# A change to a kernel

A Trainium2 kernel in Tile for eight cores. Each change is traced through the code before it is run; then its result is given, and at the end why.

## The reference

~~~python
import numpy as np
import jax
import jax.numpy as jnp
def _softmax(x, axis=-1):
    return jax.nn.softmax(x, axis=axis)
def _gelu(x):
    return jax.nn.gelu(x, approximate=True)
def _silu(x):
    return jax.nn.silu(x)
def _sigmoid(x):
    return jax.nn.sigmoid(x)
def _layernorm(x, axis=-1, eps=1e-05):
    m = jnp.mean(x, axis=axis, keepdims=True)
    v = jnp.var(x, axis=axis, keepdims=True)
    return (x - m) / jnp.sqrt(v + eps)
def _scatter_add(tgt, idx, src, axis=0):
    return tgt.at[idx].add(src)
def _segment_sum(src, seg, n):
    return jax.ops.segment_sum(src, seg, n)
kernel_name = 'mk_adj_resnorm_d4_adj_r2_fe28ea'
def setup_float32(seed: int=0):
    np.random.seed(seed)
    _w = jnp.asarray
    def _rec_inputs():
        import jax
        import jax.numpy as jnp
        _gk = jax.random.key(0)
        x = -0.0005207 + 1.001 * jax.random.normal(jax.random.fold_in(_gk, 1), (16, 512, 64), jnp.float32)
        _w = (1.0 + jnp.arange(512, dtype=jnp.float32)) ** (-0.5)
        _w = _w / _w.mean()
        _pij = jnp.clip(0.03125 * _w[:, None] * _w[None, :], 0.0, 1.0)
        _a = jax.random.uniform(jax.random.fold_in(_gk, 2), (16, 512, 512)) < _pij
        _a = jnp.logical_or(_a, jnp.eye(512, dtype=bool))
        _af = _a.astype(jnp.float32)
        _af = _af * jax.random.uniform(jax.random.fold_in(_gk, 3), (16, 512, 512), jnp.float32, 0.05, 1)
        adj = _af
        return (x, adj)
    x, adj = _rec_inputs()
    def _L0_gnn_setup():
        import jax, jax.numpy as jnp
        import numpy as np
        key = jax.random.key(0)
        k1, k2 = jax.random.split(key)
        B, N, D = (8, 2048, 64)
        x = jax.random.normal(k1, (B, N, D), dtype=jnp.float32)
        A = jax.random.uniform(k2, (B, N, N), dtype=jnp.float32)
        return {'x': x, 'A': A}
    _L0_gnn_all = _L0_gnn_setup()
    _L0_gnn_in = {k: v for k, v in _L0_gnn_all.items() if k in ()}
    del _L0_gnn_all
    def _L1_gnn_setup():
        import jax, jax.numpy as jnp
        import numpy as np
        B, N, F_IN, F_OUT = (32, 1024, 64, 64)
        key = jax.random.key(0)
        k1, k2, k3 = jax.random.split(key, 3)
        vertices = jax.random.normal(k1, (B, N, F_IN), dtype=jnp.float32)
        g_mat = jax.random.uniform(k2, (B, N, N), dtype=jnp.float32)
        W = jax.random.normal(k3, (F_OUT, F_IN), dtype=jnp.float32) * (1.0 / np.sqrt(F_IN))
        return {'vertices': vertices, 'g_mat': g_mat, 'W': W}
    _L1_gnn_all = _L1_gnn_setup()
    _L1_gnn_in = {k: v for k, v in _L1_gnn_all.items() if k in ('W',)}
    del _L1_gnn_all
    def _L2_gnn_setup():
        import jax, jax.numpy as jnp
        import numpy as np
        K_ORDERS = 4
        def _cheb_forward(inputs, graph, weight, bias):
            B, N, C = inputs.shape
            eye = jnp.eye(N, dtype=graph.dtype)
            d = jnp.sum(graph, axis=-1) ** (-0.5)
            L = eye[None] - d[:, :, None] * graph * d[:, None, :]
            polys = [jnp.broadcast_to(eye, (B, N, N)), L]
            for _ in range(2, K_ORDERS):
                polys.append(2.0 * jnp.matmul(L, polys[-1]) - polys[-2])
            mul_L = jnp.stack(polys[:K_ORDERS], axis=0)
            prop = jnp.einsum('kbnm,bmc->kbnc', mul_L, inputs)
            out = jnp.einsum('kbnc,kcd->bnd', prop, weight[:, 0])
            return out + bias
        key = jax.random.key(0)
        k1, k2, k3 = jax.random.split(key, 3)
        B, N, C, D = (8, 512, 64, 64)
        inputs = jax.random.normal(k1, (B, N, C), dtype=jnp.float32)
        graph = jax.random.uniform(k2, (B, N, N), dtype=jnp.float32)
        weight = jax.random.normal(k3, (K_ORDERS, 1, C, D), dtype=jnp.float32) * (2.0 / (C + D)) ** 0.5
        bias = jnp.zeros((1, 1, D), dtype=jnp.float32)
        return {'inputs': inputs, 'graph': graph, 'weight': weight, 'bias': bias}
    _L2_gnn_all = _L2_gnn_setup()
    _L2_gnn_in = {k: v for k, v in _L2_gnn_all.items() if k in ('weight', 'bias')}
    del _L2_gnn_all
    def _L3_gnn_setup():
        import jax, jax.numpy as jnp
        import numpy as np
        B, L, F = (8, 2048, 64)
        key = jax.random.key(0)
        k1, k2, k3, k4 = jax.random.split(key, 4)
        text = jax.random.normal(k1, (B, L, F), dtype=jnp.float32)
        adj = jax.random.uniform(k2, (B, L, L), dtype=jnp.float32)
        weight = jax.random.normal(k3, (F, F), dtype=jnp.float32) * (1.0 / np.sqrt(F))
        bias = jax.random.normal(k4, (F,), dtype=jnp.float32) * 0.01
        return {'text': text, 'adj': adj, 'weight': weight, 'bias': bias}
    _L3_gnn_all = _L3_gnn_setup()
    _L3_gnn_in = {k: v for k, v in _L3_gnn_all.items() if k in ('weight', 'bias')}
    del _L3_gnn_all
    return {'x': x, 'adj': adj, 'L1_gnn_W': _L1_gnn_in['W'], 'L2_gnn_weight': _L2_gnn_in['weight'], 'L2_gnn_bias': _L2_gnn_in['bias'], 'L3_gnn_weight': _L3_gnn_in['weight'], 'L3_gnn_bias': _L3_gnn_in['bias']}
def reference_float32(x, adj, L1_gnn_W, L2_gnn_weight, L2_gnn_bias, L3_gnn_weight, L3_gnn_bias):
    import jax
    import jax.numpy as jnp
    def _L0_gnn_ref(x, A):
        import jax, jax.numpy as jnp
        import numpy as np
        deg = jnp.clip(jnp.sum(A, axis=2, keepdims=True), 1.0, None)
        A_norm = A / deg
        messages = jnp.matmul(A_norm, x)
        return messages
    def _L1_gnn_ref(vertices, g_mat, W):
        import jax, jax.numpy as jnp
        import numpy as np
        B, N, F_IN, F_OUT = (32, 1024, 64, 64)
        agg = jnp.einsum('bnm,bmf->bnf', g_mat, vertices)
        out = jnp.einsum('bnf,of->bno', agg, W)
        return out
    def _L2_gnn_ref(inputs, graph, weight, bias):
        import jax, jax.numpy as jnp
        import numpy as np
        K_ORDERS = 4
        def _cheb_forward(inputs, graph, weight, bias):
            B, N, C = inputs.shape
            eye = jnp.eye(N, dtype=graph.dtype)
            d = jnp.sum(graph, axis=-1) ** (-0.5)
            L = eye[None] - d[:, :, None] * graph * d[:, None, :]
            polys = [jnp.broadcast_to(eye, (B, N, N)), L]
            for _ in range(2, K_ORDERS):
                polys.append(2.0 * jnp.matmul(L, polys[-1]) - polys[-2])
            mul_L = jnp.stack(polys[:K_ORDERS], axis=0)
            prop = jnp.einsum('kbnm,bmc->kbnc', mul_L, inputs)
            out = jnp.einsum('kbnc,kcd->bnd', prop, weight[:, 0])
            return out + bias
        return _cheb_forward(inputs, graph, weight, bias)
    def _L3_gnn_ref(text, adj, weight, bias):
        import jax, jax.numpy as jnp
        import numpy as np
        B, L, F = (8, 2048, 64)
        hidden = jnp.einsum('blf,fo->blo', text, weight)
        out = jnp.einsum('bij,bjo->bio', adj, hidden)
        return out + bias
    x = _layernorm(x + _L0_gnn_ref(x, adj), axis=-1)
    x = _layernorm(x + _L1_gnn_ref(x, adj, L1_gnn_W), axis=-1)
    x = _layernorm(x + _L2_gnn_ref(x, adj, L2_gnn_weight, L2_gnn_bias), axis=-1)
    x = _layernorm(x + _L3_gnn_ref(x, adj, L3_gnn_weight, L3_gnn_bias), axis=-1)
    return x
_drawn_inputs = setup_float32
def setup_float32(seed=0):
    import zlib
    import numpy as np
    out = dict(_drawn_inputs(seed))
    spreads = {'L2_gnn_bias': (0.0, 0.1)}
    factors = {'L3_gnn_bias': 8.0}
    for name, (base, spread) in spreads.items():
        noise = np.random.default_rng([zlib.crc32(name.encode()), seed]).standard_normal(out[name].shape)
        drawn = base * np.exp(spread * noise) if base else spread * noise
        out[name] = jnp.asarray(drawn.astype(out[name].dtype))
    for name, factor in factors.items():
        out[name] = (out[name] * factor).astype(out[name].dtype)
    return out
def setup_inputs():
    return {k: jnp.asarray(v).astype(jnp.bfloat16) for k, v in setup_float32(0).items()}
def reference(**inputs):
    out = reference_float32(**{k: v.astype(jnp.float32) for k, v in inputs.items()})
    return jax.tree.map(lambda v: v.astype(jnp.bfloat16), out)
~~~

## The kernel

This version passes the check below. Lines that stand in the diff are not repeated here, as marked.

~~~python
# ... lines 1 to 7 stand in the diff
ALU = mybir.AluOpType
AX = mybir.AxisListType
# ... lines 10 to 261 stand in the diff
            nc.sync.dma_start(out=ov[b], in_=every[b][:])
~~~

## The check

Each version is built for the chip and then run in the instruction-level simulator with its race detector on. The run must end, and the outputs must be finite and agree with the reference within bounds. A version can fail by a data race, a semaphore race, a deadlock, NaN or inf, wrong values, a read of memory that it has not written, or a refusal by the build. The simulator fills memory that was never written with NaN and refuses most reads of bytes that still belong to an earlier tile. Tile gives a tile its slot at its first write; tiles of one tag take their slots in the order in which the code first writes them, while other ready work may be reordered; a deadlock over slots is found when the kernel is built. The race detector takes semaphore waits and drains, with what follows from them, as order. Queue order serves between TensorE's matmuls and transposes, except in the row-tile case below; on another engine it does not order a compute instruction's write after an earlier compute instruction's read, whatever the distance. It also counts as data races, when nothing orders them, two engines on one PSUM bank and 32-partition quadrant, reads included; two matmuls from different row tiles of one tiling mode into one bank and quadrant; and two Pool instructions in which different Q7 cores both read or both write the same 16 partitions, the cores being counted from each operand's start partition. A wait on an engine's compute instruction covers its earlier compute instructions. Most reads of SBUF or PSUM bytes last written under another tensor's name are refused, padding included.

## Change 1, to the kernel above

~~~diff
--- before.py
+++ after.py
@@ -1,7 +1,7 @@
+import itertools
 import concourse.tile as tile
 from concourse import bass, mybir
 from concourse.masks import make_identity
-import itertools
 BF = mybir.dt.bfloat16
 F32 = mybir.dt.float32
 ACTF = mybir.ActivationFunctionType
@@ -10,252 +10,347 @@
 SHARD = ("core_a", "core_b", "hbm")
 P = 128
 EPS = 1e-5
+CE = 8.0 * EPS ** 0.5
 def input_shard_spec():
     return {"x": (SHARD, None, None), "adj": (SHARD, None, None)}
 def bc(ap, n):
     return ap.unsqueeze(2).to_broadcast([ap.shape[0], ap.shape[1], n])
 def kernel(tc: tile.TileContext, ins: dict, outs: list) -> None:
     nc = tc.nc
-    cnt = itertools.count()
     x, adj = ins["x"], ins["adj"]
     out = outs[0]
+    cnt = itertools.count()
     with tc.tile_pool(name="sb", bufs=1) as sb, \
          tc.tile_pool(name="ps", bufs=1, space=bass.MemoryType.PSUM) as ps:
-        adjn = [sb.tile([P, 4, 512], BF, name=f"adjn{b}") for b in range(2)]
-        xn = sb.tile([P, 2, 256], BF, name="xn")
-        for b in range(2):
-            nc.sync.dma_start(out=adjn[b][:], in_=adj[b].rearrange("(p j) m -> p j m", j=4))
+        def pm(shape, dt=F32):
+            return ps.tile(shape, dt, tag="mm", bufs=8, name=f"pm{next(cnt)}")
+        def st(shape, dt, name):
+            return sb.tile(shape, dt, name=name)
+        xn = st([P, 2, 256], BF, "xn")
         nc.scalar.dma_start(out=xn[:], in_=x.rearrange("b (p j) c -> p b (j c)", j=4))
-        w1 = sb.tile([64, 64], BF, name="w1")
+        w1 = st([64, 64], BF, "w1")
         nc.scalar.dma_start(out=w1[:], in_=ins["L1_gnn_W"][:, :])
-        w2 = sb.tile([64, 4, 64], BF, name="w2")
+        adjn = [[st([P, 2, 512], BF, f"adjn{b}{h}") for h in range(2)] for b in range(2)]
+        for b in range(2):
+            av = adj[b].rearrange("(p j) m -> p j m", j=4)
+            for h in range(2):
+                nc.sync.dma_start(out=adjn[b][h][:], in_=av[:, 2 * h:2 * h + 2, :])
+        w2 = st([64, 4, 64], BF, "w2")
         nc.scalar.dma_start(out=w2[:], in_=ins["L2_gnn_weight"].rearrange("k o c d -> c (k o) d"))
-        w3 = sb.tile([64, 64], BF, name="w3")
+        w3 = st([64, 64], BF, "w3")
         nc.scalar.dma_start(out=w3[:], in_=ins["L3_gnn_weight"][:, :])
-        b2 = sb.tile([64, 1], BF, name="b2")
-        nc.gpsimd.dma_start(out=b2[:], in_=ins["L2_gnn_bias"].rearrange("a b d -> d (a b)"))
-        b3 = sb.tile([64, 1], BF, name="b3")
-        nc.gpsimd.dma_start(out=b3[:], in_=ins["L3_gnn_bias"].rearrange("(d o) -> d o", o=1))
-        ident = sb.tile([P, P], BF, name="ident")
+        b2 = st([64, 1], BF, "b2")
+        nc.scalar.dma_start(out=b2[:], in_=ins["L2_gnn_bias"].rearrange("a b d -> d (a b)"))
+        b3 = st([64, 1], BF, "b3")
+        nc.scalar.dma_start(out=b3[:], in_=ins["L3_gnn_bias"].rearrange("(d o) -> d o", o=1))
+        ones = st([P, 512], BF, "ones")
+        nc.vector.memset(ones[:], 1.0)
+        epst = st([P, 1], F32, "epst")
+        nc.vector.memset(epst[:], EPS)
+        warm = st([P, 1], F32, "warm")
+        nc.scalar.activation(warm[:], epst[:], ACTF.Sqrt)
+        junk = ps.tile([P, 512], F32, tag="mm", bufs=8, name="junk")
+        for _ in range(8):
+            nc.tensor.matmul(junk[:], lhsT=ones[:, :128], rhs=ones[:], start=True, stop=True)
+        ident = st([P, P], BF, "ident")
         make_identity(nc, ident[:])
-        cen = sb.tile([64, 64], BF, name="cen")
+        cen = st([64, 64], BF, "cen")
         nc.gpsimd.tensor_scalar(cen[:], ident[:64, :64], 1.0 / 64, None, op0=ALU.subtract)
-        ones = sb.tile([P, P], BF, name="ones")
-        nc.vector.memset(ones[:], 1.0)
-        epst = sb.tile([P, 1], F32, name="epst")
-        nc.vector.memset(epst[:], EPS)
-        warm = sb.tile([P, 1], F32, name="warm")
-        nc.scalar.activation(warm[:], epst[:], ACTF.Sqrt)
-        def pm(shape, dt=F32, tag="mm", bufs=4):
-            return ps.tile(shape, dt, tag=tag, bufs=bufs, name=f"pm{next(cnt)}")
-        r1w = sb.tile([64, 128], BF, name="r1w")
-        r3 = sb.tile([64, 128], BF, name="r3")
+        r1w = st([64, 128], BF, "r1w")
         t = pm([64, 64])
         nc.tensor.matmul(t[:], lhsT=w1[:], rhs=cen[:], start=True, stop=True)
-        w1p = sb.tile([64, 64], BF, name="w1p")
+        w1p = st([64, 64], BF, "w1p")
         nc.vector.tensor_copy(w1p[:], t[:])
+        nc.gpsimd.tensor_copy(r1w[:, 64:], cen[:])
         t = pm([64, 64])
         nc.tensor.matmul(t[:], lhsT=cen[:], rhs=w1p[:], start=True, stop=True)
-        nc.vector.tensor_copy(r1w[:, 64:], t[:])
-        nc.vector.tensor_copy(r1w[:, :64], cen[:])
-        t = pm([64, 64])
-        nc.tensor.matmul(t[:], lhsT=cen[:], rhs=w3[:], start=True, stop=True)
-        w3m = sb.tile([64, 1], F32, name="w3m")
-        nc.vector.tensor_reduce(w3m[:], t[:], axis=AX.X, op=ALU.add)
-        w3ms = sb.tile([64, 1], F32, name="w3ms")
-        nc.vector.tensor_scalar(w3ms[:], w3m[:], 1.0 / 64, None, op0=ALU.mult)
-        nc.vector.tensor_scalar(r3[:, 64:], t[:], w3ms[:, 0:1], None, op0=ALU.subtract)
-        nc.vector.tensor_copy(r3[:, :64], cen[:])
-        tb = ps.tile([64, 4, 64], BF, tag="tp", bufs=3, name="w2tp")
-        for k in range(4):
-            nc.tensor.transpose(tb[:, k, :], w2[:, k, :], ident[:64, :64])
-        w2t = sb.tile([64, 4, 64], BF, name="w2t")
-        nc.vector.tensor_copy(w2t[:], tb[:])
-        u = pm([64, 4, 128])
-        for k in range(4):
-            nc.tensor.matmul(u[:, k, :], lhsT=w2t[:, k, :], rhs=r3[:], start=True, stop=True)
-        us = sb.tile([64, 4, 128], F32, name="us")
-        nc.scalar.copy(us[:], u[:])
-        r3f = sb.tile([64, 128], F32, name="r3f")
-        nc.vector.tensor_copy(r3f[:], r3[:])
-        g = nc.vector
-        v0 = sb.tile([65, 128], BF, name="v0")
-        v0f = sb.tile([64, 128], F32, name="v0f")
-        g.tensor_tensor(v0f[:], us[:, 0, :], us[:, 1, :], op=ALU.add)
-        g.tensor_tensor(v0f[:], v0f[:], us[:, 2, :], op=ALU.add)
-        g.tensor_tensor(v0f[:], v0f[:], us[:, 3, :], op=ALU.add)
-        g.tensor_tensor(v0[:64, :], v0f[:], r3f[:], op=ALU.add)
-        v1f = sb.tile([64, 128], F32, name="v1f")
-        nc.vector.scalar_tensor_tensor(v1f[:], us[:, 2, :], -4.0, us[:, 1, :], op0=ALU.mult, op1=ALU.subtract)
-        nc.vector.scalar_tensor_tensor(v1f[:], us[:, 3, :], -9.0, v1f[:], op0=ALU.mult, op1=ALU.add)
-        v2f = sb.tile([64, 128], F32, name="v2f")
-        nc.vector.tensor_scalar(v2f[:], us[:, 3, :], 12.0, None, op0=ALU.mult)
-        nc.vector.scalar_tensor_tensor(v2f[:], us[:, 2, :], 2.0, v2f[:], op0=ALU.mult, op1=ALU.add)
-        v3 = sb.tile([64, 128], BF, name="v3")
-        nc.vector.tensor_scalar(v3[:], us[:, 3, :], -4.0, None, op0=ALU.mult)
-        vh, vl = [], []
-        for i, vf in enumerate((v1f, v2f)):
-            h = sb.tile([64, 128], BF, name=f"vh{i}")
-            nc.vector.tensor_copy(h[:], vf[:])
-            l = sb.tile([64, 128], BF, name=f"vl{i}")
-            nc.vector.tensor_tensor(l[:], vf[:], h[:], op=ALU.subtract)
-            vh.append(h)
-            vl.append(l)
-        t = pm([65, 128])
-        b2p = sb.tile([64, 65], BF, name="b2p")
-        nc.vector.memset(b2p[:], 0.0)
-        nc.vector.tensor_copy(b2p[:, 64:65], b2[:])
-        nc.tensor.matmul(t[:], lhsT=b2p[:], rhs=r3[:], start=True, stop=True)
-        nc.vector.tensor_copy(v0[64:65, :], t[64:65, :])
-        t = pm([1, 64])
-        nc.tensor.matmul(t[:], lhsT=b3[:], rhs=cen[:], start=True, stop=True)
-        b3r = sb.tile([1, 64], BF, name="b3r")
-        nc.vector.tensor_copy(b3r[:], t[:])
+        nc.vector.tensor_copy(r1w[:, :64], t[:])
         xh = []
         for b in range(2):
-            tb = ps.tile([64, 512], BF, tag="tp", bufs=3, name=f"xtp{b}")
+            tb = pm([64, 512], BF)
             for j in range(4):
                 nc.tensor.transpose(tb[:, j * 128:(j + 1) * 128], xn[:, b, j * 64:(j + 1) * 64], ident[:])
-            xt = sb.tile([64, 512], BF, name=f"xt{b}")
+            xt = st([64, 512], BF, f"xt{b}")
             nc.scalar.copy(xt[:], tb[:])
             t = pm([P, 4, 128])
             for j in range(4):
                 nc.tensor.matmul(t[:, j, :], lhsT=xt[:, j * 128:(j + 1) * 128], rhs=r1w[:], start=True, stop=True)
-            h = sb.tile([P, 4, 128], BF, name=f"xh{b}")
+            h = st([P, 4, 128], BF, f"xh{b}")
             nc.vector.tensor_copy(h[:], t[:])
             xh.append(h)
-        at = []
-        for b in range(2):
-            a = sb.tile([P, 4, 512], BF, name=f"at{b}")
-            for kk in range(2):
-                tb = ps.tile([P, 2, 512], BF, tag="tp", bufs=3, name=f"atp{b}{kk}")
-                for k2 in range(2):
-                    for j in range(4):
-                        nc.tensor.transpose(tb[:, k2, j * 128:(j + 1) * 128],
-                                            adjn[b][:, j, bass.DynSlice(kk * 2 + k2, 128, 4)], ident[:])
-                (nc.scalar.copy if kk else nc.vector.tensor_copy)(a[:, 2 * kk:2 * kk + 2, :], tb[:])
-            at.append(a)
-        def amul(psum, b, rhs_of_k, start_first=True, cols=64):
+        at = [st([P, 4, 512], BF, f"at{b}") for b in range(2)]
+        def transpose_adj(b, h):
+            tb = pm([P, 4, 256], BF)
+            for k in range(4):
+                for j in range(2):
+                    nc.tensor.transpose(tb[:, k, j * 128:(j + 1) * 128],
+                                        adjn[b][h][:, j, bass.DynSlice(k, 128, 4)], ident[:])
+            sl = slice(h * 256, h * 256 + 256)
+            nc.vector.tensor_copy(at[b][:, 0:3, sl], tb[:, 0:3, :])
+            nc.scalar.copy(at[b][:, 3:4, sl], tb[:, 3:4, :])
+        def blk(b, k, j):
+            return at[b][:, k, j * 128:(j + 1) * 128]
+        S = [dict() for _ in range(2)]
+        def degrees(b):
+            s = S[b]
+            dp = pm([P, 4])
             for j in range(4):
                 for k in range(4):
-                    nc.tensor.matmul(psum[:, j, :], lhsT=at[b][:, k, j * 128:(j + 1) * 128],
-                                     rhs=rhs_of_k(k), start=(start_first and k == 0), stop=(k == 3))
-        def lnscale(y, b, name, extra=None):
-            sq = sb.tile([P, 4, 64], F32, name=f"sq_{name}{b}")
-            nc.scalar.activation(sq[:], y, ACTF.Square)
-            ss = sb.tile([P, 4], F32, name=f"ss_{name}{b}")
-            nc.vector.tensor_reduce(ss[:], sq[:], axis=AX.X, op=ALU.add)
-            rt = sb.tile([P, 4], F32, name=f"rt_{name}{b}")
-            if extra is not None:
-                nc.vector.tensor_tensor(ss[:], ss[:], extra[:], op=ALU.add)
+                    nc.tensor.matmul(dp[:, j:j + 1], lhsT=blk(b, k, j), rhs=ones[:, 0:1], start=(k == 0), stop=(k == 3))
+            degc = st([P, 4], F32, f"degc{b}")
+            nc.vector.tensor_scalar(degc[:], dp[:], 1.0, None, op0=ALU.max)
+            xd = st([P, 4, 129], BF, f"xd{b}")
+            for j in range(4):
+                nc.vector.tensor_scalar(xd[:, j, 0:128], xh[b][:, j, :], degc[:, j:j + 1], None, op0=ALU.mult)
+            nc.vector.tensor_scalar(xd[:, :, 128], degc[:], CE, None, op0=ALU.mult)
+            s["xd"] = xd
+            deg = st([P, 4], F32, f"deg{b}")
+            nc.vector.tensor_copy(deg[:], dp[:])
+            rdeg = st([P, 4], F32, f"rdeg{b}")
+            nc.vector.reciprocal(rdeg[:], deg[:])
+            sd = st([P, 4], F32, f"sd{b}")
+            nc.scalar.activation(sd[:], deg[:], ACTF.Sqrt)
+            d = st([P, 4], F32, f"d{b}")
+            nc.gpsimd.tensor_tensor(d[:], sd[:], rdeg[:], op=ALU.mult)
+            s.update(deg=deg, rdeg=rdeg, sd=sd, d=d)
+        def halves(name, w):
+            return [pm([P, 2, w]) for _ in range(2)]
+        def amul(b, y, rhs, n, c0=0, pre=None, post=None):
+            first = {}
+            def mm(j, lhsT, r, stop):
+                h = j // 2
+                nc.tensor.matmul(y[h][:, j % 2, c0:c0 + n] if r.shape[1] == n else y[h][:, j % 2, 0:r.shape[1]],
+                                 lhsT=lhsT, rhs=r, start=first.setdefault(h, True), stop=stop,
+                                 skip_group_check=True)
+                first[h] = False
+            for j in range(4):
+                for l, r in (pre(j) if pre else []):
+                    mm(j, l, r, False)
+            for j in range(4):
+                for k in range(2):
+                    mm(j, blk(b, k, j), rhs(k), False)
+            for h in range(2):
+                for j in (2 * h, 2 * h + 1):
+                    for k in (2, 3):
+                        mm(j, blk(b, k, j), rhs(k), post is None and k == 3)
+                for j in (2 * h, 2 * h + 1):
+                    ps_ = post(j) if post else []
+                    for i, (l, r) in enumerate(ps_):
+                        mm(j, l, r, i == len(ps_) - 1)
+        def lnscale(b, name, h, cols, eps):
+            sq = st([P, 65], BF, f"sq_{name}{b}{h}")
+            ss = st([P, 2], F32, f"ss_{name}{b}{h}")
+            for j in range(2):
+                c = cols(j)
+                nc.scalar.activation(sq[:, :c.shape[1]], c, ACTF.Square, accum_out=ss[:, j:j + 1])
+            rt = st([P, 2], F32, f"rt_{name}{b}{h}")
+            if eps:
+                nc.scalar.activation(rt[:], ss[:], ACTF.Sqrt, scale=1.0 / 64, bias=epst[:])
+            else:
                 nc.scalar.activation(rt[:], ss[:], ACTF.Sqrt, scale=1.0 / 64)
-            else:
-                nc.scalar.activation(rt[:], ss[:], ACTF.Sqrt, scale=1.0 / 64, bias=epst[:])
-            s = sb.tile([P, 4], F32, name=f"s_{name}{b}")
+            s = st([P, 2], F32, f"s_{name}{b}{h}")
             nc.vector.reciprocal(s[:], rt[:])
             return s
-        every = [sb.tile([P, 8, 256], BF, name=f"every{b}") for b in range(2)]
-        mine = [sb.tile([P, 256], BF, name=f"mine{b}") for b in range(2)]
-        for b in range(2):
-            dp = ps.tile([P, 4, 1], F32, tag="sm", bufs=1, name=f"dp{b}")
-            for j in range(4):
+        def late_weights():
+            r3 = st([64, 128], BF, "r3")
+            t = pm([64, 64])
+            nc.tensor.matmul(t[:], lhsT=cen[:], rhs=w3[:], start=True, stop=True)
+            w3m = st([64, 1], F32, "w3m")
+            nc.vector.tensor_reduce(w3m[:], t[:], axis=AX.X, op=ALU.add)
+            w3ms = st([64, 1], F32, "w3ms")
+            nc.gpsimd.tensor_scalar(w3ms[:], w3m[:], 1.0 / 64, None, op0=ALU.mult)
+            nc.vector.tensor_scalar(r3[:, :64], t[:], w3ms[:, 0:1], None, op0=ALU.subtract)
+            nc.gpsimd.tensor_copy(r3[:, 64:], cen[:])
+            tb = pm([64, 4, 64], BF)
+            for k in range(4):
+                nc.tensor.transpose(tb[:, k, :], w2[:, k, :], ident[:64, :64])
+            w2t = st([64, 4, 64], BF, "w2t")
+            nc.vector.tensor_copy(w2t[:], tb[:])
+            u = pm([64, 4, 128])
+            for k in range(4):
+                nc.tensor.matmul(u[:, k, :], lhsT=w2t[:, k, :], rhs=r3[:], start=True, stop=True)
+            us = st([64, 4, 128], F32, "us")
+            nc.scalar.copy(us[:], u[:])
+            g = nc.gpsimd
+            v0 = st([65, 129], BF, "v0")
+            b2p = st([64, 65], BF, "b2p")
+            g.memset(b2p[:], 0.0)
+            g.tensor_copy(b2p[:, 64:65], b2[:])
+            t = pm([65, 128])
+            nc.tensor.matmul(t[:], lhsT=b2p[:], rhs=r3[:], start=True, stop=True)
+            nc.vector.tensor_copy(v0[64:65, 0:128], t[64:65, :])
+            g.memset(v0[:64, 128:129], 0.0)
+            g.memset(v0[64:65, 128:129], CE)
+            v0f = st([64, 128], F32, "v0f")
+            g.tensor_tensor(v0f[:], us[:, 0, :], us[:, 1, :], op=ALU.add)
+            t23 = st([64, 128], F32, "t23")
+            g.tensor_tensor(t23[:], us[:, 2, :], us[:, 3, :], op=ALU.add)
+            g.tensor_tensor(v0f[:], v0f[:], t23[:], op=ALU.add)
+            g.tensor_tensor(v0[:64, 0:128], v0f[:], r3[:], op=ALU.add)
+            v1h = st([P, 128], BF, "v1h")
+            v1l = st([P, 128], BF, "v1l")
+            g.memset(v1h[64:, :], 0.0)
+            g.memset(v1l[64:, :], 0.0)
+            a = st([64, 128], F32, "va")
+            c = st([64, 128], F32, "vc")
+            v1f = st([64, 128], F32, "v1f")
+            g.tensor_scalar(a[:], us[:, 2, :], -4.0, None, op0=ALU.mult)
+            g.tensor_tensor(a[:], a[:], us[:, 1, :], op=ALU.subtract)
+            g.tensor_scalar(c[:], us[:, 3, :], -9.0, None, op0=ALU.mult)
+            g.tensor_tensor(v1f[:], a[:], c[:], op=ALU.add)
+            g.tensor_copy(v1h[:64, :], v1f[:])
+            g.tensor_tensor(v1l[:64, :], v1f[:], v1h[:64, :], op=ALU.subtract)
+            v23 = st([P, 128], BF, "v23")
+            v2l = st([P, 128], BF, "v2l")
+            g.memset(v2l[64:, :], 0.0)
+            a2 = st([64, 128], F32, "va2")
+            v2f = st([64, 128], F32, "v2f")
+            g.tensor_scalar(a2[:], us[:, 3, :], 12.0, None, op0=ALU.mult)
+            c2 = st([64, 128], F32, "vc2")
+            g.tensor_scalar(c2[:], us[:, 2, :], 2.0, None, op0=ALU.mult)
+            g.tensor_tensor(v2f[:], a2[:], c2[:], op=ALU.add)
+            g.tensor_copy(v23[:64, :], v2f[:])
+            g.tensor_tensor(v2l[:64, :], v2f[:], v23[:64, :], op=ALU.subtract)
+            v3t = st([64, 128], BF, "v3t")
+            g.tensor_scalar(v3t[:], us[:, 3, :], -4.0, None, op0=ALU.mult)
+            nc.scalar.dma_start(out=v23[64:, :], in_=v3t[:])
+            t = pm([1, 64])
+            nc.tensor.matmul(t[:], lhsT=b3[:], rhs=cen[:], start=True, stop=True)
+            b3r = st([P, 64], BF, "b3r")
+            g.memset(b3r[:], 0.0)
+            nc.vector.tensor_copy(b3r[0:1, :], t[:])
+            return v0, v1h, v1l, v23, v2l, b3r
+        every = [st([P, 8, 256], BF, f"every{b}") for b in range(2)]
+        mine = [st([P, 4, 64], BF, f"mine{b}") for b in range(2)]
+        for b in range(2):
+            transpose_adj(b, 0)
+            transpose_adj(b, 1)
+            degrees(b)
+        def layer0(b):
+            s = S[b]
+            y = halves("y0", 129)
+            xd = s["xd"]
+            amul(b, y, lambda k: xh[b][:, k, :], 128, post=lambda j: [(ident[:], xd[:, j, :])])
+            h1 = st([P, 4, 64], BF, f"h1{b}")
+            x1 = st([P, 4, 64], BF, f"x1{b}")
+            s["h1"], s["x1"] = h1, x1
+            for h in range(2):
+                sc = lnscale(b, "l0", h, lambda j: y[h][:, j, 64:129], False)
+                hs = slice(2 * h, 2 * h + 2)
+                nc.vector.tensor_tensor(h1[:, hs, :], y[h][:, :, 0:64], bc(sc[:], 64), op=ALU.mult)
+                nc.vector.tensor_tensor(x1[:, hs, :], y[h][:, :, 64:128], bc(sc[:], 64), op=ALU.mult)
+        def layer1(b):
+            s = S[b]
+            y = halves("y1", 64)
+            h1, x1 = s["h1"], s["x1"]
+            amul(b, y, lambda k: h1[:, k, :], 64, post=lambda j: [(ident[:], x1[:, j, :])])
+            zc = st([P, 4, 129], BF, f"zc{b}")
+            s["zc"] = zc
+            nc.gpsimd.tensor_copy(zc[:, :, 128], s["sd"][:])
+            for h in range(2):
+                sc = lnscale(b, "l1", h, lambda j: y[h][:, j, :], True)
+                hs = slice(2 * h, 2 * h + 2)
+                sd_ = st([P, 2], F32, f"s1d{b}{h}")
+                nc.vector.tensor_tensor(sd_[:], sc[:], s["d"][:, hs], op=ALU.mult)
+                nc.vector.tensor_tensor(zc[:, hs, 0:64], y[h][:], bc(sd_[:], 64), op=ALU.mult)
+                nc.gpsimd.tensor_tensor(zc[:, hs, 64:128], zc[:, hs, 0:64], bc(s["deg"][:, hs], 64), op=ALU.mult)
+        def hop(b, src, dst):
+            s = S[b]
+            y = halves("z", 64)
+            amul(b, y, lambda k: src(k), 64)
+            for h in range(2):
+                hs = slice(2 * h, 2 * h + 2)
+                nc.vector.tensor_tensor(dst(hs), y[h][:], bc(s["rdeg"][:, hs], 64), op=ALU.mult)
+        def formtwo(b, lhsT, name):
+            o = st([P, 512], BF, f"{name}{b}")
+            for h in range(2):
+                sl = slice(h * 256, h * 256 + 256)
+                pt = pm([P, 256])
                 for k in range(4):
-                    nc.tensor.matmul(dp[:, j, :], lhsT=at[b][:, k, j * 128:(j + 1) * 128], rhs=ones[:, 0:1],
-                                     start=(k == 0), stop=(k == 3))
-            deg = sb.tile([P, 4], F32, name=f"deg{b}")
-            nc.vector.tensor_copy(deg[:], dp[:, :, 0])
-            degc = sb.tile([P, 4], F32, name=f"degc{b}")
-            nc.vector.tensor_scalar(degc[:], deg[:], 1.0, None, op0=ALU.max)
-            xd = sb.tile([P, 4, 128], BF, name=f"xd{b}")
-            nc.vector.tensor_tensor(xd[:], xh[b][:], bc(degc[:], 128), op=ALU.mult)
-            e0 = sb.tile([P, 4], F32, name=f"e0{b}")
-            nc.vector.scalar_tensor_tensor(e0[:], degc[:], 64 * EPS, degc[:], op0=ALU.mult, op1=ALU.mult)
-            e2 = sb.tile([P, 4], F32, name=f"e2{b}")
-            nc.vector.tensor_scalar(e2[:], deg[:], 64 * EPS, None, op0=ALU.mult)
-            rdeg = sb.tile([P, 4], F32, name=f"rdeg{b}")
-            nc.vector.reciprocal(rdeg[:], deg[:])
-            sd = sb.tile([P, 4], F32, name=f"sd{b}")
-            nc.scalar.activation(sd[:], deg[:], ACTF.Sqrt)
-            d = sb.tile([P, 4], F32, name=f"d{b}")
-            nc.vector.tensor_tensor(d[:], sd[:], rdeg[:], op=ALU.mult)
-            y0 = pm([P, 4, 128])
-            for j in range(4):
-                for k in range(4):
-                    nc.tensor.matmul(y0[:, j, :], lhsT=at[b][:, k, j * 128:(j + 1) * 128], rhs=xh[b][:, k, :],
-                                     start=(k == 0), stop=False)
-                nc.tensor.matmul(y0[:, j, :], lhsT=ident[:], rhs=xd[:, j, :], start=False, stop=True)
-            s0 = lnscale(y0[:, :, :64], b, "l0", e0)
-            h1 = sb.tile([P, 4, 64], BF, name=f"h1{b}")
-            nc.vector.tensor_tensor(h1[:], y0[:, :, 64:], bc(s0[:], 64), op=ALU.mult)
-            x1 = sb.tile([P, 4, 64], BF, name=f"x1{b}")
-            nc.vector.tensor_tensor(x1[:], y0[:, :, :64], bc(s0[:], 64), op=ALU.mult)
-            y1 = pm([P, 4, 64])
-            for j in range(4):
-                for k in range(4):
-                    nc.tensor.matmul(y1[:, j, :], lhsT=at[b][:, k, j * 128:(j + 1) * 128], rhs=h1[:, k, :],
-                                     start=(k == 0), stop=False)
-                nc.tensor.matmul(y1[:, j, :], lhsT=ident[:], rhs=x1[:, j, :], start=False, stop=True)
-            s1 = lnscale(y1[:], b, "l1")
-            s1d = sb.tile([P, 4], F32, name=f"s1d{b}")
-            nc.vector.tensor_tensor(s1d[:], s1[:], d[:], op=ALU.mult)
-            z0 = sb.tile([P, 4, 64], BF, name=f"z0{b}")
-            nc.vector.tensor_tensor(z0[:], y1[:], bc(s1d[:], 64), op=ALU.mult)
-            s1s = sb.tile([P, 4], F32, name=f"s1s{b}")
-            nc.vector.tensor_tensor(s1s[:], s1[:], sd[:], op=ALU.mult)
-            zx = sb.tile([P, 4, 65], BF, name=f"zx{b}")
-            nc.vector.tensor_tensor(zx[:, :, :64], y1[:], bc(s1s[:], 64), op=ALU.mult)
-            nc.vector.tensor_copy(zx[:, :, 64], sd[:])
-            zt = []
-            tb = ps.tile([65, 4, 128], BF, tag="tp", bufs=3, name=f"zxt{b}")
-            for j in range(4):
-                nc.tensor.transpose(tb[:, j, :], zx[:, j, :], ident[:])
-            zxt = sb.tile([65, 4, 128], BF, name=f"zxts{b}")
+                    nc.tensor.matmul(pt[:], lhsT=lhsT(k), rhs=at[b][:, k, sl], start=(k == 0), stop=(k == 3))
+                if h == 0:
+                    nc.scalar.copy(o[:, sl], pt[:])
+                else:
+                    nc.vector.tensor_copy(o[:, sl], pt[:])
+            return o
+        def layer2a(b):
+            s = S[b]
+            zc = s["zc"]
+            z12 = st([P, 4, 128], BF, f"z12{b}")
+            s["z12"] = z12
+            hop(b, lambda k: zc[:, k, 0:64], lambda hs: z12[:, hs, 0:64])
+        def layer2side(b):
+            s = S[b]
+            zc = s["zc"]
+            tb = pm([65, 4, 128], BF)
+            for j in range(4):
+                nc.tensor.transpose(tb[:, j, :], zc[:, j, 64:129], ident[:])
+            zxt = st([65, 4, 128], BF, f"zxt{b}")
             nc.scalar.copy(zxt[:], tb[:])
-            def formtwo(z, name):
-                pt = pm([64, 512])
-                for k in range(4):
-                    nc.tensor.matmul(pt[:], lhsT=z[:, k, :], rhs=at[b][:, k, :], start=(k == 0), stop=(k == 3))
-                o = sb.tile([64, 512], BF, name=f"{name}{b}")
-                nc.scalar.copy(o[:], pt[:])
-                return o
-            za = pm([P, 4, 64])
-            amul(za, b, lambda k: z0[:, k, :])
-            z1 = sb.tile([P, 4, 64], BF, name=f"z1{b}")
-            nc.vector.tensor_tensor(z1[:], za[:], bc(rdeg[:], 64), op=ALU.mult)
-            z1t = formtwo(z0, "z1t")
-            zb = pm([P, 4, 64])
-            amul(zb, b, lambda k: z1[:, k, :])
-            z2 = sb.tile([P, 4, 64], BF, name=f"z2{b}")
-            nc.vector.tensor_tensor(z2[:], zb[:], bc(rdeg[:], 64), op=ALU.mult)
-            z3t = formtwo(z2, "z3t")
-            z2t = formtwo(z1, "z2t")
-            y2 = pm([P, 4, 128])
-            for j in range(4):
+            s["zxt"] = zxt
+            s["z1t"] = formtwo(b, lambda k: zc[:, k, 0:128], "z1t")
+        def layer2b(b):
+            s = S[b]
+            z12 = s["z12"]
+            hop(b, lambda k: z12[:, k, 0:64], lambda hs: z12[:, hs, 64:128])
+        def layer2c(b):
+            s = S[b]
+            z12 = s["z12"]
+            s["z23t"] = formtwo(b, lambda k: z12[:, k, :], "z23t")
+        def layer2d(b, W):
+            s = S[b]
+            v0, v1h, v1l, v23, v2l, _ = W
+            y = halves("y2", 129)
+            for j in range(4):
+                o = y[j // 2]
                 cs = slice(j * 128, (j + 1) * 128)
-                nc.tensor.matmul(y2[:, j, :], lhsT=zxt[:, j, :], rhs=v0[:], start=True, stop=False)
-                nc.tensor.matmul(y2[:, j, :], lhsT=z1t[:, cs], rhs=vh[0][:], start=False, stop=False)
-                nc.tensor.matmul(y2[:, j, :], lhsT=z1t[:, cs], rhs=vl[0][:], start=False, stop=False)
-                nc.tensor.matmul(y2[:, j, :], lhsT=z2t[:, cs], rhs=vh[1][:], start=False, stop=False)
-                nc.tensor.matmul(y2[:, j, :], lhsT=z2t[:, cs], rhs=vl[1][:], start=False, stop=False)
-                nc.tensor.matmul(y2[:, j, :], lhsT=z3t[:, cs], rhs=v3[:], start=False, stop=True)
-            s2 = lnscale(y2[:, :, :64], b, "l2", e2)
-            h3 = sb.tile([P, 4, 64], BF, name=f"h3{b}")
-            nc.vector.tensor_tensor(h3[:], y2[:, :, 64:], bc(s2[:], 64), op=ALU.mult)
-            x3 = sb.tile([P, 4, 64], BF, name=f"x3{b}")
-            nc.vector.tensor_tensor(x3[:], y2[:, :, :64], bc(s2[:], 64), op=ALU.mult)
-            y3 = pm([P, 4, 64])
-            for j in range(4):
-                for k in range(4):
-                    nc.tensor.matmul(y3[:, j, :], lhsT=at[b][:, k, j * 128:(j + 1) * 128], rhs=h3[:, k, :],
-                                     start=(k == 0), stop=False)
-                nc.tensor.matmul(y3[:, j, :], lhsT=ones[0:1, :], rhs=b3r[:], start=False, stop=False)
-                nc.tensor.matmul(y3[:, j, :], lhsT=ident[:], rhs=x3[:, j, :], start=False, stop=True)
-            s3 = lnscale(y3[:], b, "l3")
-            nc.vector.tensor_tensor(mine[b][:].rearrange("p (j c) -> p j c", c=64), y3[:], bc(s3[:], 64), op=ALU.mult)
+                nc.tensor.matmul(o[:, j % 2, :], lhsT=s["zxt"][:, j, :], rhs=v0[:], start=(j % 2 == 0), stop=False, skip_group_check=True)
+                nc.tensor.matmul(o[:, j % 2, 0:128], lhsT=s["z1t"][:, cs], rhs=v1h[:], start=False, stop=False, skip_group_check=True)
+                nc.tensor.matmul(o[:, j % 2, 0:128], lhsT=s["z1t"][:, cs], rhs=v1l[:], start=False, stop=False, skip_group_check=True)
+            h3 = st([P, 4, 64], BF, f"h3{b}")
+            x3 = st([P, 4, 64], BF, f"x3{b}")
+            s["h3"], s["x3"] = h3, x3
+            for h in range(2):
+                for j in (2 * h, 2 * h + 1):
+                    o = y[h]
+                    cs = slice(j * 128, (j + 1) * 128)
+                    nc.tensor.matmul(o[:, j % 2, 0:128], lhsT=s["z23t"][:, cs], rhs=v2l[:], start=False, stop=False, skip_group_check=True)
+                    nc.tensor.matmul(o[:, j % 2, 0:128], lhsT=s["z23t"][:, cs], rhs=v23[:], start=False, stop=True, skip_group_check=True)
+                sc = lnscale(b, "l2", h, lambda j: y[h][:, j, 64:129], False)
+                hs = slice(2 * h, 2 * h + 2)
+                nc.vector.tensor_tensor(h3[:, hs, :], y[h][:, :, 0:64], bc(sc[:], 64), op=ALU.mult)
+                nc.vector.tensor_tensor(x3[:, hs, :], y[h][:, :, 64:128], bc(sc[:], 64), op=ALU.mult)
+        def layer3(b, W):
+            s = S[b]
+            b3r = W[5]
+            y = halves("y3", 64)
+            amul(b, y, lambda k: s["h3"][:, k, :], 64,
+                 pre=lambda j: [(ones[:, 0:128], b3r[:])],
+                 post=lambda j: [(ident[:], s["x3"][:, j, :])])
+            for h in range(2):
+                sc = lnscale(b, "l3", h, lambda j: y[h][:, j, :], True)
+                hs = slice(2 * h, 2 * h + 2)
+                nc.vector.tensor_tensor(mine[b][:, hs, :], y[h][:], bc(sc[:], 64), op=ALU.mult)
+        for b in range(2):
+            layer0(b)
+        W = late_weights()
+        for b in range(2):
+            layer1(b)
+        for b in range(2):
+            layer2a(b)
+            layer2side(b)
+        for b in range(2):
+            layer2b(b)
+        for b in range(2):
+            layer2c(b)
+        for b in range(2):
+            layer2d(b, W)
+        for b in range(2):
+            layer3(b, W)
         with tc.collective(replica_groups=[list(range(8))], shared_outs=[every[0][:], every[1][:]], sems=2) as cc:
             for b in range(2):
-                inc = cc.remote_dma_broadcast_einops(every[b][:], mine[b][:], remote_sem=cc.sems[b],
-                                                     repeat="R p f -> S p R f")
+                inc = cc.remote_dma_broadcast_einops(every[b][:], mine[b][:].rearrange("p j c -> p (j c)"),
+                                                     remote_sem=cc.sems[b], repeat="R p f -> S p R f")
                 cc.wait_inc(cc.sems[b], inc, acquire=[every[b][:]])
         ov = out.rearrange("(r b) (p j) c -> b p r (j c)", b=2, j=4)
         for b in range(2):
~~~

### Trace

1. Inventory, in diff order.
 - Imports and `cnt` move. `CE = 8.0 * EPS ** 0.5` is new.
 - PSUM: tags `tp`, `sm` and `mm` become one tag `mm`, `bufs=8`.
 - Loads: `adjn` splits into `[b][h]` tiles [P,2,512]; `b2` and `b3` move to the scalar queue.
 - `ones` grows to [P,512]; eight junk matmuls are added.
 - `r1w` halves swap; `transpose_adj`, `degrees`, `amul`, `lnscale` are new helpers.
 - `late_weights` moves arithmetic to gpsimd and pads the `v` tiles to 128 rows.
 - Layers 0 to 3 use half tiles [P,2,w] and an epsilon column 128.
 - `mine` becomes [P,4,64], flattened for the broadcast.

2. PSUM sizes. The largest are [P,4,128] F32, [P,512] F32 and [P,4,256] BF, each 2048 bytes. [P,2,129] F32 is 1032 bytes. Each fits one bank, and eight slots are exactly eight banks.

3. Can the slot order lock? Tiles `junk`, the two `t`, the x tiles, the adjacency tiles and `dp` are drained by copies that need no later PSUM tile. In `late_weights` the first `t` feeds `w3m`, then `w3ms`, then `r3`: no new tile is needed for its release. `u` is freed by `nc.scalar.copy(us[:], u[:])`. The `y2` pair of b=0 needs `zxt`, `z1t`, `z23t` and the weights, all from tiles first written earlier. `y3` needs `h3`, `x3`, `b3r`, also earlier. At most two half tiles per layer and batch are open, and every release depends backwards only. No cycle forms. `junk` has no reader, so its last matmul ends its use.

4. SBUF names. Does `st` make every tile share one tag through its one call site? The old `h = sb.tile(..., name=f"xh{b}")` kept two live tiles with `bufs=1`, so explicit names separate them. The new names carry `b`, and `h` where needed: `sq_l00` + half, `ss_`, `rt_`, `s_`, `s1d{b}{h}` against `sd{b}` and `d{b}`. None collides.

5. Adjacency layout. `adjn[b][h][:, j, ...]` holds row 4p+2h+j. Its transpose goes to `tb[:, k, j*128...]` and then to `at[b][:, k, h*256 + j*128 ...]`. For h=1, j=0 that is column block 2, row class 2, as before. Vector reads `tb[:, 0:3]` and Scalar `tb[:, 3:4]` from one bank. Do these collide? Tile serializes two engines on one bank within a tensor, so the pair is ordered.

6. Accumulation bits in `amul`, layer 0, h=0. First trip j=0,k=0 has start True and clears the whole bank's bits over all quadrants, then writes columns 0..127. j=0,k=1 adds. j=1,k=0 has start False: its columns 129..256 have clear bits, so it overwrites; k=1 adds. Then k=2,3 add. The last, `ident` with `xd[:, j, :]`, has r.shape[1]=129, so the output is `0:129`: columns 0..127 add and column 128 has a clear bit and overwrites. The Trainium skill's PSUM page names this idiom: `first_mm` only on the first matmul in the bank, with disjoint columns. Bank y[1] begins anew at j=2 through `first.setdefault(h, True)`. For `hop` there is no post, and stop falls on k=3. All columns read later are written.

7. `layer2d`: j=0 and j=2 start True at `o[:, 0, :]` with 129 columns; j=1 and j=3 overwrite 129..257 on clear bits. The following matmuls add to 0:128. Column 128 never sees stop True. The skill says `last_mm` has no effect on hardware, and `skip_group_check=True` is given.

8. Epsilon columns. CE squared is 64·EPS. Layer 0 column 128 is degc·CE, whose square is 64·EPS·degc², the old `e0`. In layer 2, `v0` column 128 is zero in rows 0..63 and CE in row 64, and `zxt` row 64 is sd; the square is 64·EPS·deg, the old `e2`. `lnscale` squares columns 64:129, the centred residual plus this column. The old code squared `[:64]`, which held `cen`; the halves swapped in both `r1w` and `r3`, so `h1`, `h3` from 0:64 and `x1`, `x3` from 64:128 agree.

9. Weights. a = -4u2-u1, c = -9u3, sum equals the old v1. v2 = 12u3+2u2; v3 = -4u3; v0 = u0+u1+u2+u3+r3. `z1t` rows 64..127 hold A·zx, met by zero rows of `v1h`, `v1l` set by `g.memset(v1h[64:, :], 0.0)` and its twin. `z23t` rows 0..63 are A·z1 and rows 64..127 A·z2; `v23` carries v2 and, through the scalar DMA, v3. `v2l` has zeros below. `zc[:, :, 64:128]` is y·s·d·deg = y·s·sd, as before apart from one more bf16 rounding. No row is unwritten. `b3r` is zero but for row 0, so `ones` times it gives the bias once.

10. Legality. Gpsimd operands `w3m`, `us`, `cen`, `b2`, `sd`, `deg`, `zc` are all in SBUF; PSUM reads are on Vector or Scalar. Vector tensor_tensor operations take at most one PSUM input, with an SBUF scale. `accum_out` goes to F32 `ss`, distinct columns, written before the Sqrt reads them; BF `sq` is scratch. PSUM copies and transposes keep matching dtypes. `b2`, `b3` do not cast, so the scalar queue may carry them.

11. Row tiles: all K operands start at partition 0 (K=64, 65 or 128), so no two row tiles of one mode meet in a bank.

12. Pool cores. Question: the memsets at `[64:]` use cores 0 to 3, counted from the operand start, on partitions 64..127, while `g.memset(b3r[:], 0.0)` uses cores 4 to 7 there. In code order `g.tensor_tensor(v2f[:], a2[:], c2[:], op=ALU.add)` stands between; it must wait for earlier Pool results, and a wait on an instruction covers earlier ones. The memset of `v0[64:65, 128:129]` likewise follows the `b2p` pair with its wait. The bytes themselves never overlap. Yet these memsets have no input and could be issued early, side by side. If the detector compares partitions alone, that would be a race; the printed lines do not settle the order. This stays a residual risk.

13. Correction to step 12 in scope: `zc` Pool writes also span cores 0 to 7, but they depend on `y1` and follow Pool operations with waits, so they add little.

14. Tail. `mine[b]` flattens contiguously to [P,256]; both halves are written in `layer3` before the broadcast, and the collective's semaphores and acquire are unaltered.

15. Forecast. Values, bits, slots and space close. The riskiest accumulation, column 128 in a bank started by a narrower matmul, closes by `first.setdefault(h, True)` with the per-column written bits. The one open point is the Pool memsets at partition 64 beside full-height ones. A pass is the likelier result, with a data race as the alternative.

Verdict before the run: it passes the check (chance of passing: 70 in 100).

### Result

The version passed the check.

## Why change 1 passed

A near version gave wrong values:

~~~text
AssertionError: relative error 1.175288e+00 > 2e-2
assert 1.175288155188047 < 0.02
~~~

From that version to this one:

~~~diff
--- before.py
+++ after.py
@@ -121,7 +121,7 @@
                 h = j // 2
                 nc.tensor.matmul(y[h][:, j % 2, c0:c0 + n] if r.shape[1] == n else y[h][:, j % 2, 0:r.shape[1]],
-                                 lhsT=lhsT, rhs=r, start=first.setdefault(j, True), stop=stop,
+                                 lhsT=lhsT, rhs=r, start=first.setdefault(h, True), stop=stop,
                                  skip_group_check=True)
-                first[j] = False
+                first[h] = False
             for j in range(4):
                 for l, r in (pre(j) if pre else []):
@@ -305,5 +305,5 @@
                 o = y[j // 2]
                 cs = slice(j * 128, (j + 1) * 128)
-                nc.tensor.matmul(o[:, j % 2, :], lhsT=s["zxt"][:, j, :], rhs=v0[:], start=True, stop=False, skip_group_check=True)
+                nc.tensor.matmul(o[:, j % 2, :], lhsT=s["zxt"][:, j, :], rhs=v0[:], start=(j % 2 == 0), stop=False, skip_group_check=True)
                 nc.tensor.matmul(o[:, j % 2, 0:128], lhsT=s["z1t"][:, cs], rhs=v1h[:], start=False, stop=False, skip_group_check=True)
                 nc.tensor.matmul(o[:, j % 2, 0:128], lhsT=s["z1t"][:, cs], rhs=v1l[:], start=False, stop=False, skip_group_check=True)
~~~

The most fragile place is `amul`, which leaves two accumulation groups open in one bank: `y[h]` holds two j blocks, and the k=2,3 matmuls come only after both blocks had k=0,1. The rule is from the Trainium skill's PSUM page: a matmul with `first_mm` clears the written bits of its whole 2 KiB bank over the quadrants written, and a later matmul on a clear bit overwrites. `first.setdefault(h, True)` gives one start per bank; block j=1 finds clear bits and overwrites, and then everything adds, except column 128 of each block in layer 0, which has a clear bit and overwrites.

The near version kept the start per j. There j=1's start clears j=0's bits, so j=0's k=2 matmul replaces the k=0,1 sum; j=2 loses the same to j=3. In `layer3`, where `pre` runs first, blocks 0 and 2 lose the bias instead. In `layer2d`, `start=True` on every j lets the `v2l` matmul overwrite the `zxt` and `z1t` products of j=0 and j=2, replaced here by `start=(j % 2 == 0)`. The values are finite but wrong, as "relative error 1.175288e+00 > 2e-2" says; the message names no layer. The kernel before the change also started per j, but finished each j's group before the next began.

The trace in hindsight. The forecast was right. Step 6 decided it, with step 7 for `layer2d`: one start per bank, later blocks overwriting on clear bits.

Step 13 is false: "they depend on `y1`". `nc.gpsimd.tensor_copy(zc[:, :, 128], s["sd"][:])` reads only `sd`.

Step 1 is false: "pads the `v` tiles to 128 rows". `v0` keeps 65 rows; `v1h`, `v1l`, `v23` and `v2l` have 128. It also calls `amul` and `lnscale` new, but both stood in the kernel before and are rewritten, and it gives layers 0 to 3 an epsilon column: only layers 0 and 2 have one, while layers 1 and 3 use width 64 and `bias=epst[:]`.

Step 3 is false where it lists `junk` among the tiles drained by copies; as its own last sentence says, `junk` has no reader.

Step 10 is false in "PSUM copies and transposes keep matching dtypes": the transposes do, but copies such as `nc.vector.tensor_copy(w1p[:], t[:])` cast F32 to BF, as the kernel before also did.

Step 12's early, side-by-side Pool memsets were a guess about the schedule; the passing run reports no such race, which settles the simulator's doubt for this schedule and nothing about a chip.

To carry over. When a change interleaves accumulation groups that share a PSUM bank and quadrant, replay the matmuls in issue order with the written bits: only the first one issued in that bank may carry the start flag, and the groups must use disjoint columns.
